# A change to a kernel

A Trainium2 kernel in raw Bass. Each change is traced through the code before it is run; then its result is given, and at the end why.

## The inputs

From the reference program:

~~~python
kernel_name = 'mk_xattn_ffn_d2_seqx_r8_ad4d0c'
~~~

The reference program's inputs, by name, type and shape:

~~~text
x: float32 [2, 512, 128]
ctx_1024: float32 [2, 77, 128]
mask_BxS2_bk0: bool [2, 77]
L0_xattn_Wq: float32 [128, 128]
L0_xattn_Wk: float32 [128, 128]
L0_xattn_Wv: float32 [128, 128]
L0_xattn_Wo: float32 [128, 128]
L0_ffn_W1: float32 [8, 512, 128]
L0_ffn_W2: float32 [8, 128, 512]
L0_ffn_Wr: float32 [8, 128]
L1_xattn_rms_scale: float32 [128]
L1_xattn_q_w: float32 [4, 128, 32]
L1_xattn_kv_w: float32 [2, 1, 128, 32]
L1_xattn_out_w: float32 [4, 32, 128]
L1_ffn_W: float32 [128, 128]
L1_ffn_Wp: float32 [32, 128]
L1_ffn_bp: float32 [32]
L1_ffn_sim: float32 [32, 4]
L1_ffn_temp: float32 [1]
L1_ffn_Wd0: float32 [1, 128]
L1_ffn_Wu0: float32 [128, 1]
L1_ffn_Wd1: float32 [2, 128]
L1_ffn_Wu1: float32 [128, 2]
L1_ffn_Wd2: float32 [4, 128]
L1_ffn_Wu2: float32 [128, 4]
L1_ffn_Wd3: float32 [8, 128]
L1_ffn_Wu3: float32 [128, 8]
~~~

## The kernel

This version passes the check below. Parts that the changes do not touch are left out, as marked.

~~~python
import concourse.bass as bass
from concourse import mybir
from contextlib import ExitStack
P = 128
B, S, D = 2, 512, 128
NT = S // P
TILES = B * NT
NQ, TQ = 4, 2
SQ = TQ * P
KC = 77
KCP = 80
H0, HD0 = 16, 8
GH = 4
G0 = H0 // GH
VS = GH * HD0
NB, BK = 3, 103
KB = (0, 103, 205)
H1, HD1 = 4, 32
E, F = 8, 512
FC = F // P
E1 = 4
RANKS = [1, 2, 4, 8]
RMAX = max(RANKS)
RSUM = E1 * RMAX
PROJ = 32
LAG = 4
NH = 6
NST = 4
NY = 3
PAIRS = FC // 2
UQ = E * PAIRS
UNITS = NQ * UQ
NEVER = -(2.0 ** 100)
CLAMP = 4.605170185988091
EULER = 2.718281828459045
def columns(*widths):
    out, at = {}, 0
    for name, n in widths:
        out[name] = slice(at, at + n)
        at += n
    return out, at
# ... lines 42 to 45 left out
W1, W1W = columns(("r", E), ("q", D), ("qrot", D), ("k", D), ("krot", D), ("v", HD1), ("o", D), ("rms", 1),
                  ("pd", PROJ + E1 + RSUM), ("base", D), ("up", D), ("bp", PROJ + E1), ("sim", E1 * PROJ), ("temp", 1))
def fused_layers(nc, x, ctx_nat, ctx_t, ctx_4, mask, c0, w0, c1, w1, up_w, down_w, out):
# ... lines 49 to 51 left out
    ALU = mybir.AluOpType
    ACT = mybir.ActivationFunctionType
    AX = mybir.AxisListType
    UH = NB * 2
    with ExitStack() as ctx:
        def sb(name, shape, dt=fp32):
            return ctx.enter_context(nc.sbuf_tensor(name, shape, dt))
        def sem(name):
            return ctx.enter_context(nc.semaphore(name))
        def sems(name, n=B):
            return [sem(f"{name}{k}") for k in range(n)]
        PS = ctx.enter_context(nc.psum_tensor("PS", [P, 8, 512], fp32))
# ... lines 64 to 67 left out
        X = sb("X", [P, TILES, D])
        Z = sb("Z", [P, TILES, D])
        stats = sb("stats", [P, TILES, 6]); mv = sb("mv", [P, TILES, 2])
        rstd = sb("rstd", [P, TILES]); ve = sb("ve", [P, TILES]); mhalf = sb("mhalf", [P, TILES]); one = sb("one", [P, 1])
        ZT = sb("ZT", [P, B * S])
# ... lines 73 to 98 left out
        OnT1, rs1, gdT = flat[:, 4 * SQ:5 * SQ], flat[:, 5 * SQ:6 * SQ], flat[0:RSUM, 6 * SQ:7 * SQ]
# ... lines 100 to 103 left out
        simn = sb("simn", [P, E1, PROJ]); sims = sb("sims", [P, E1]); tscale = sb("tscale", [P, 1])
        ld_x = sems("ld_x"); ld_id = sem("ld_id"); ld_ctx = sem("ld_ctx"); ld_ctx4 = sem("ld_ctx4"); ld_wk = sem("ld_wk"); ld_wq = sem("ld_wq"); ld_wvo = sem("ld_wvo")
        ld_c0 = sem("ld_c0"); ld_c1 = sem("ld_c1"); ld_w1 = sem("ld_w1"); ld_ctxn = sem("ld_ctxn")
        ld_mask = sem("ld_mask"); ld_up = sems("ld_up", NST); ld_down = sem("ld_down")
        dve_step = sem("dve_step"); pool_step = sem("pool_step")
        stats0_ok = sems("stats0_ok"); rstd0_ok = sems("rstd0_ok"); z0_ok = sems("z0_ok"); zt0_ps = sems("zt0_ps"); zt0_ok = sems("zt0_ok")
        stats_ok = sems("stats_ok", NQ); rstd_ok = sems("rstd_ok", NQ); z_ok = sems("z_ok", NQ); zt_ps = sems("zt_ps", NQ); zt_ok = sems("zt_ok", NQ); x_ok = sems("x_ok", NQ)
        warm_ok = sem("warm_ok"); consts = sem("consts"); idr_ok = sem("idr_ok"); kones = sem("kones")
        k_ps = sem("k_ps"); k_hi = sem("k_hi"); k2_ok = sem("k2_ok"); k_ok = sems("k_ok"); v_ps = sem("v_ps"); v_ok = sem("v_ok")
        q_ps = sems("q_ps"); q_hi = sems("q_hi"); q_raw = sem("q_raw"); q_ok = sems("q_ok")
        nat_ps = sem("nat_ps"); nat_max = sem("nat_max"); m_cat = sem("m_cat"); m_ps = sem("m_ps"); m_even = sem("m_even"); m_odd = sem("m_odd")
        sc_ps = sem("sc_ps"); exp_ok = sem("exp_ok"); pv_ok = sem("pv_ok")
        ont_ok = sem("ont_ok"); proj_ps = sem("proj_ps")
        w_hi = sem("w_hi"); w_up = sem("w_up"); z_hi = sems("z_hi", NQ); zsplit_ok = sems("zsplit_ok", NQ)
        lg_ps = sem("lg_ps"); lg_read = sem("lg_read"); margin = sem("margin"); gw_ok = sem("gw_ok")
        h_ps = sem("h_ps"); silu_ok = sem("silu_ok"); down_ok = sem("down_ok"); y_used = sem("y_used")
        c_ss = sem("c_ss"); c_rms = sem("c_rms"); mn_ok = sem("mn_ok"); mn_ps = sem("mn_ps"); mnt_ok = sem("mnt_ok")
        kv1_ps = sem("kv1_ps"); kv1_read = sem("kv1_read"); kb_ok = sem("kb_ok"); k1_ok = sem("k1_ok"); w1s_ok = sem("w1s_ok"); fill_ok = sem("fill_ok")
        q1_ps = sem("q1_ps"); q1_rot = sem("q1_rot"); q1_hi = sem("q1_hi"); q1_ok = sem("q1_ok")
        nat1_ps = sem("nat1_ps"); sub1_ok = sem("sub1_ok"); exp1_ok = sem("exp1_ok")
        tr1_ps = sem("tr1_ps"); pt1_ok = sem("pt1_ok"); pv1_ok = sem("pv1_ok")
        ont1_ok = sem("ont1_ok"); proj1_ps = sem("proj1_ps")
        sim_ss = sem("sim_ss"); sim_rn = sem("sim_rn"); g_ok = sem("g_ok"); wm_ps = sem("wm_ps"); wm_ok = sem("wm_ok"); base_ps = sem("base_ps"); t_min = sem("t_min"); t_exp = sem("t_exp")
        pd_ps = sem("pd_ps"); pss_ok = sem("pss_ok"); prn_ok = sem("prn_ok"); d_ok = sem("d_ok"); ex_ok = sem("ex_ok")
        gd_ok = sem("gd_ok"); gd_ps = sem("gd_ps"); gdt_ok = sem("gdt_ok"); f_ps = sem("f_ps")
        stored = sem("stored")
        x_d = x.rearrange("b (t p) d -> p (b t) d", p=P)
        out_d = out.rearrange("b (t p) d -> p (b t) d", p=P)
        QBANK = ((1, 2, 3, 4), (1, 2, 3, 1))
        TURN1 = (4, 5, 6, 7)
        OUT0 = (5, 5, 6, 7)
        TURN2 = (6, 6, 6, 0)
        QK = (7, 7, 7, 1)
        NAT1 = ((6, 7), (6, 7), (6, 7), (2, 3))
        PV1 = (6, 6, 6, 0)
        LASTPV = (0, 7)
        OUT1 = (7, 7, 7, 1)
        TURN3 = (5, 5, 5, 2)
        PD = (5, 5, 5, 3)
        GD = (5, 5, 6, 6)
        LAST = (5, 5, 5, 4)
        UP = (5, 5, 6, 7)
        ROUTES = (slice(0, 2), slice(2, 4), slice(4, 8))
        def quarter(q):
            return slice(q * TQ, (q + 1) * TQ)
        def columns_of(q):
            return slice(q * SQ, (q + 1) * SQ)
        def tiles(b):
            return slice(b * NT, (b + 1) * NT)
        def tokens(b):
            return slice(b * S, (b + 1) * S)
        block = ctx.enter_context(nc.Block())
        @block.sync
        def _(sp):
            def part(cols):
                return w0[:, cols]
            sp.dma_start(X[:, tiles(0), :], x_d[:, tiles(0), :]).then_inc(ld_x[0], 16)
            sp.dma_start(W0s[:, W0["q"]], part(W0["q"])).then_inc(ld_wq, 16)
            sp.dma_start(X[:, tiles(1), :], x_d[:, tiles(1), :]).then_inc(ld_x[1], 16)
            sp.dma_start(ctx4[:, :, :], ctx_4).then_inc(ld_ctx4, 16)
            sp.dma_start(W0s[:, W0["v"].start:W0["o"].stop], part(slice(W0["v"].start, W0["o"].stop))).then_inc(ld_wvo, 16)
            sp.dma_start(C1s[:, :], c1).then_inc(ld_c1, 16)
            sp.dma_start(W1s[:, :], w1).then_inc(ld_w1, 16)
            sp.dma_start(ctxn[:, :, :], ctx_nat).then_inc(ld_ctxn, 16)
            sp.dma_start(maskw[:, :], mask).then_inc(ld_mask, 16)
            for e in range(NST):
                sp.dma_start(Wst[:, e, :], up_w[e]).then_inc(ld_up[e], 16)
            for half in range(2):
                es = slice(half * E // 2, (half + 1) * E // 2)
                sp.dma_start(W2s[:, es, :, :], down_w[:, es, :, :]).then_inc(ld_down, 16)
            for e in range(NST, E):
                sp.wait_ge(w_up, e - NST + 1)
                sp.dma_start(Wst[:, e - NST, :], up_w[e]).then_inc(ld_up[e - NST], 16)
            for q in range(NQ):
                sp.wait_ge(x_ok[q], 3)
                sp.dma_start(out_d[:, quarter(q), :], X[:, quarter(q), :]).then_inc(stored, 16)
            sp.wait_ge(stored, 16 * NQ)
        @block.gpsimd
        def _(pool):
            def link(ins, count=[0]):
                count[0] += 1
                ins.then_inc(pool_step, 1)
                pool.wait_ge(pool_step, count[0])
            def inverse_root_first(b):
                pool.wait_ge(stats0_ok[b], 1)
                nc.gpsimd.tensor_tensor(rstd[:, tiles(b)], ve[:, tiles(b)], mhalf[:, tiles(b)], ALU.pow).then_inc(rstd0_ok[b], 1)
                pool.wait_ge(rstd0_ok[b], 1)
            def inverse_root(layer, q):
                pool.wait_ge(stats_ok[q], layer)
                nc.gpsimd.tensor_tensor(rstd[:, quarter(q)], ve[:, quarter(q)], mhalf[:, quarter(q)], ALU.pow).then_inc(rstd_ok[q], 1)
                pool.wait_ge(rstd_ok[q], layer)
            def split_weights(e):
                k = e % NST
                pool.wait_ge(ld_up[k], 16 * (e // NST + 1))
                nc.gpsimd.tensor_tensor(W1hi[:, e, :], Wst[:, k, :], one[:, :].broadcast_to([P, F]), ALU.mult).then_inc(w_hi, 1)
                pool.wait_ge(w_hi, e + 1)
                nc.gpsimd.tensor_tensor(W1lo[:, e, :], Wst[:, k, :], W1hi[:, e, :].bitcast(fp32), ALU.subtract).then_inc(w_up, 1)
                pool.wait_ge(w_up, e + 1)
            def proj_norms(q):
                pool.wait_ge(pss_ok, q + 1)
                nc.gpsimd.tensor_tensor(rn[:, quarter(q)], ss[:, quarter(q)], mhalf[:, quarter(q)], ALU.pow).then_inc(prn_ok, 1)
                pool.wait_ge(prn_ok, q + 1)
            def low_rank_power(q):
                pool.wait_ge(d_ok, q + 1)
                nc.gpsimd.tensor_tensor(ex[:, quarter(q), :], euler[:, :, :], ex[:, quarter(q), :], ALU.pow).then_inc(ex_ok, 1)
                pool.wait_ge(ex_ok, q + 1)
            link(nc.gpsimd.memset(mhalf[:, :], -0.5))
# ... lines 211 to 274 left out
        def _(act):
# ... lines 276 to 279 left out
            def copy(to, source):
                return nc.scalar.activation(to, source, ACT.Copy)
            def zt_first(b):
                act.wait_ge(zt0_ps[b], 1)
                copy(ZT[:, tokens(b)], PS[:, 0, :]).then_inc(zt0_ok[b], 1)
            def q_high(b, g):
                act.wait_ge(q_ps[b], g + 1)
                copy(Qaug[0:96, b, g, :], PS[0:96, QBANK[b][g], :]).then_inc(q_hi[b], 1)
                if b:
                    copy(H[32:64, g, :], PS[32:64, QBANK[b][g], :]).then_inc(q_raw, 1)
            def k_high(n):
                act.wait_ge(k_ps, n + 1)
                copy(K2[:, 2 * n:2 * n + 2, :, :].rearrange("p g b k -> p (g b k)"), PS[0:96, 6 + n, 0:2 * B * KC]).then_inc(k_hi, 1)
            def m_rows(b):
                act.wait_ge(m_ps, b + 1)
                for g in (0, 2):
                    copy(Qaug[96:P, b, g, :], PS[32 * g:32 * g + 32, 4, :]).then_inc(m_even, 1)
            def exps(b, u):
                n = UH * b + u
                act.wait_ge(sc_ps, n + 1)
                if b:
                    act.wait_ge(pv_ok, u // 2 + 1)
                bank = 2 * (n % 2)
                nc.scalar.activation(PT[:, u, :, :], PS[0:BK, bank:bank + 2, :], ACT.Exp,
                                     scale=float(HD0) ** -0.5).then_inc(exp_ok, 1)
            def z_split(q):
                act.wait_ge(zt_ps[q], 1)
                copy(Zhi[:, columns_of(q)], PS[:, TURN1[q], 0:SQ]).then_inc(z_hi[q], 1)
                copy(ZT[:, columns_of(q)], PS[:, TURN1[q], 0:SQ]).then_inc(zt_ok[q], 1)
            def key_ones(b):
                act.wait_ge(ld_c0, 16)
                copy(Kaug[96:P, b, :, :], C0s[96:P, C0["ones"]].unsqueeze(1).broadcast_to([32, G0, GH * KC])).then_inc(kones, 1)
# ... lines 312 to 331 left out
            def hidden(u):
                act.wait_ge(h_ps, u + 1)
                if u >= NH:
                    act.wait_ge(down_ok, u - NH + 1)
                nc.scalar.activation(H[:, u % NH, :], PS[:, u % 2, :], ACT.Silu).then_inc(silu_ok, 1)
            def half_tanh(n):
                act.wait_ge(margin, n + 1)
                nc.scalar.activation(gw[:, 0, ROUTES[n]], gw[:, 0, ROUTES[n]], ACT.Tanh, scale=0.5).then_inc(gw_ok, 1)
            def zt_copy(layer, q):
                act.wait_ge(zt_ps[q], layer)
                copy(ZT[:, columns_of(q)], PS[:, (TURN2, TURN3)[layer - 2][q], 0:SQ]).then_inc(zt_ok[q], 1)
            def q1_high(q):
                act.wait_ge(q1_rot, q + 1)
                copy(Q1hi[:, columns_of(q)], Qr[:, 0, :]).then_inc(q1_hi, 1)
            def exp1(q, t, n):
                act.wait_ge(rstd_ok[q], 2)
                for k in range(t, t + n):
                    act.wait_ge(sub1_ok, TQ * q + k + 1)
                    nc.scalar.activation(Pn1[:, k, :], Pn1[:, k, :], ACT.Exp, scale=rstd[:, q * TQ + k:q * TQ + k + 1]).then_inc(exp1_ok, 1)
            def turned_copy(q, t):
                act.wait_ge(tr1_ps, TQ * q + t + 1)
                if q:
                    act.wait_ge(pv1_ok, q)
                copy(PT1[:, :, t * P:(t + 1) * P], PS[0:KC, NAT1[q][t], :].rearrange("p (h n) -> p h n", h=H1)).then_inc(pt1_ok, 1)
            def low_rank_exp(q):
                act.wait_ge(d_ok, q + 1)
                nc.scalar.activation(ex[:, quarter(q), :], ex[:, quarter(q), :], ACT.Exp).then_inc(ex_ok, 1)
            def gated_down_copy(q):
                act.wait_ge(gd_ps, q + 1)
                copy(gdT, PS[0:RSUM, GD[q], 0:SQ]).then_inc(gdt_ok, 1)
            for u in range(UNITS):
                hidden(u)
# ... lines 364 to 381 left out
                if m >= 1:
                    if k == 5:
                        zt_copy(2, m - 1)
                    if k == 8:
                        q1_high(m - 1)
# ... lines 387 to 389 left out
                        turned_copy(m - 1, 0)
                        turned_copy(m - 1, 1)
                if m >= 2:
                    if k == 6:
                        zt_copy(3, m - 2)
                    if k == 13:
                        gated_down_copy(m - 2)
            nc.scalar.preload_act_table(ACT.Exp)
            zt_copy(2, 3)
            zt_copy(3, 2)
            exp1(3, 0, TQ)
            turned_copy(3, 0)
            turned_copy(3, 1)
            gated_down_copy(2)
            low_rank_exp(2)
            zt_copy(3, 3)
            low_rank_exp(3)
            gated_down_copy(3)
        @block.vector
        def _(dve):
            def link(ins, count=[0]):
                count[0] += 1
                ins.then_inc(dve_step, 1)
                dve.wait_ge(dve_step, count[0])
            def moments(span, layer, done):
                for t in range(span.start, span.stop):
                    last = nc.vector.bn_stats(stats[:, t, :], X[:, t, :])
                link(last)
                for t in range(span.start, span.stop):
                    last = nc.vector.bn_aggr(mv[:, t, :], stats[:, t, :])
                link(last)
                e1, e2 = 1e-5, 1e-6
                a, c = (HD1 * (1.0 + e2), HD1 * e1 * e2) if layer == 2 else (1.0, e1)
                nc.vector.tensor_scalar(ve[:, span], mv[:, span, 1], a, c, ALU.mult, ALU.add).then_inc(done, 1)
            def scaled(span, done):
                for t in range(span.start, span.stop):
                    last = nc.vector.tensor_scalar(Z[:, t, :], X[:, t, :], mv[:, t, 0:1], rstd[:, t:t + 1],
                                                   ALU.subtract, ALU.mult)
                last.then_inc(done, 1)
            def stats_first(b):
                dve.wait_ge(ld_x[b], 16)
                moments(tiles(b), 0, stats0_ok[b])
            def apply_first(b):
                dve.wait_ge(rstd0_ok[b], 1)
                scaled(tiles(b), z0_ok[b])
            def norm_stats(layer, q):
                if layer == 2:
                    dve.wait_ge(y_used, E * (q + 1))
                else:
                    dve.wait_ge(x_ok[q], 1 + layer // 3)
                moments(quarter(q), layer, stats_ok[q])
            def norm_apply(layer, q):
                dve.wait_ge(rstd_ok[q], layer)
                scaled(quarter(q), z_ok[q])
            def add_to_x(q, bank, at):
                nc.vector.tensor_tensor(X[:, quarter(q), :], PS[:, bank, at:at + SQ].rearrange("p (t d) -> p t d", d=D),
                                        X[:, quarter(q), :], ALU.add).then_inc(x_ok[q], 1)
            def k_low(n):
                dve.wait_ge(k_hi, n + 1)
                lo = K2[64:96, 2 * n:2 * n + 2, :, :].rearrange("p g b k -> p (g b k)")
                nc.vector.tensor_tensor(lo, PS[64:96, 6 + n, 0:2 * B * KC], lo.bitcast(fp32), ALU.subtract).then_inc(k2_ok, 1)
            def k_spread():
                dve.wait_ge(k2_ok, 2)
                dve.wait_ge(ld_c0, 16)
                nc.vector.tensor_tensor(Kaug[0:96, 0, :, :].rearrange("p g (i k) -> p g i k", i=GH), K2[:, :, 0, :].bitcast(fp32).unsqueeze(2).broadcast_to([96, G0, GH, KC]),
                                        C0s[0:96, C0["block"]].rearrange("p (i k) -> p i k", i=GH).unsqueeze(1).broadcast_to([96, G0, GH, KC]), ALU.mult).then_inc(k_ok[0], 1)
            def v_blocks(b):
                dve.wait_ge(v_ps, b + 1)
                nc.vector.tensor_tensor(V2[:, b, :, :, :], PS[0:BK, (0, 6)[b], 0:NB * D].rearrange("p (j g v) -> p j g v", j=NB, g=G0),
                                        C0s[0:BK, C0["vmask"]].rearrange("p (j v) -> p j v", j=NB).unsqueeze(2).broadcast_to([BK, NB, G0, VS]), ALU.mult).then_inc(v_ok, 1)
            def q_low(g):
                dve.wait_ge(q_hi[0], g + 1)
                lo = Qaug[32:64, 0, g, :]
                nc.vector.tensor_tensor(lo, PS[32:64, QBANK[0][g], :], lo.bitcast(fp32), ALU.subtract).then_inc(q_ok[0], 1)
            def nat_first(n):
                t, gp = n // 2, n % 2
                bank = (6, 4)[n % 2]
                dve.wait_ge(nat_ps, n + 1)
                nc.vector.tensor_reduce(negm[:, 0, t, 2 * gp:2 * gp + 2, :],
                                        PS[:, bank:bank + 2, 0:GH * KC].rearrange("p g (i k) -> p g i k", i=GH),
                                        AX.X, ALU.max, negate=True).then_inc(nat_max, 1)
            def nat_second(n):
                dve.wait_ge(nat_ps, 8 + n + 1)
                nc.vector.tensor_reduce(negm[:, 1, n // G0, n % G0, :], PS[:, 4 + n % 2, 0:GH * KC].rearrange("p (i k) -> p i k", i=GH),
                                        AX.X, ALU.max, negate=True).then_inc(nat_max, 1)
            def max_parts(b):
                dve.wait_ge(nat_max, (8, 24)[b])
                dve.wait_ge(consts, 1)
                parts = mcat[:, b, :, :].rearrange("p t (g c) -> p t g c", g=G0)
                link(nc.vector.tensor_copy(parts[:, :, :, 0:GH], negm[:, b, :, :, :]))
                nc.vector.tensor_tensor(parts[:, :, :, GH:2 * GH], negm[:, b, :, :, :], parts[:, :, :, 0:GH].bitcast(fp32), ALU.subtract).then_inc(m_cat, 1)
            def m_rows_odd(b):
                dve.wait_ge(m_ps, b + 1)
                for g in (1, 3):
                    nc.vector.tensor_copy(Qaug[96:P, b, g, :], PS[32 * g:32 * g + 32, 4, :]).then_inc(m_odd, 1)
            def normalise(q):
                dve.wait_ge(pv_ok, NB * (q // 2 + 1))
                if q >= 2:
                    dve.wait_ge(proj_ps, q - 1)
                half = slice(q % 2 * SQ, (q % 2 + 1) * SQ)
                link(nc.vector.reciprocal(rsum[:, half], PS[:, 7, half]))
                nc.vector.tensor_tensor(OnT[:, half], PS[:, 6, half], rsum[:, half], ALU.mult).then_inc(ont_ok, 1)
            def z_low(q):
                dve.wait_ge(z_hi[q], 1)
                dve.wait_ge(zt_ok[q], 1)
                nc.vector.tensor_tensor(Zlo[:, columns_of(q)], ZT[:, columns_of(q)], Zhi[:, columns_of(q)].bitcast(fp32),
                                        ALU.subtract).then_inc(zsplit_ok[q], 1)
            def first_residual(q):
                dve.wait_ge(proj_ps, q + 1)
                add_to_x(q, OUT0[q], (q == 1) * SQ)
            def centre_weights():
                dve.wait_ge(wm_ps, 1)
                for n, cols in enumerate((slice(W1["q"].start, W1["qrot"].stop), slice(W1["pd"].start, W1["base"].stop))):
                    width = cols.stop - cols.start
                    last = nc.vector.tensor_tensor(W1s[:, cols], W1s[:, cols], PS[:, 5, n * 2 * D:n * 2 * D + width], ALU.subtract)
                last.then_inc(wm_ok, 1)
            def context_norms():
                dve.wait_ge(ld_ctxn, 16)
                link(nc.vector.tensor_tensor(mn[:, :, :], ctxn[:, :, :], ctxn[:, :, :], ALU.mult))
                link(nc.vector.reduce_sum(cstat[:, :], mn[:, :, :], AX.X))
                nc.vector.tensor_scalar(cstat[:, :], cstat[:, :], 1.0 / D, 1e-6, ALU.mult, ALU.add).then_inc(c_ss, 1)
            def temperature():
                dve.wait_ge(ld_w1, 16)
                nc.vector.tensor_scalar_min(tscale[:, :], W1s[:, W1["temp"]], CLAMP).then_inc(t_min, 1)
            def weights_second():
                dve.wait_ge(ld_w1, 16)
                sim = W1s[:, W1["sim"]].rearrange("p (e n) -> p e n", e=E1)
                link(nc.vector.tensor_tensor(simq[:, :, :], sim, sim, ALU.mult))
                link(nc.vector.reduce_sum(sims[:, :], simq[:, :, :], AX.X))
                nc.vector.tensor_scalar_max(sims[:, :], sims[:, :], 1e-24).then_inc(sim_ss, 1)
                link(nc.vector.tensor_scalar_add(W1s[:, W1["rms"]], W1s[:, W1["rms"]], 1.0))
                weights = W1s[:, W1["q"].start:W1["v"].stop]
                nc.vector.tensor_scalar(weights, weights, W1s[:, W1["rms"]], None, ALU.mult).then_inc(w1s_ok, 1)
            def mask_rows():
                dve.wait_ge(ld_mask, 16)
                link(nc.vector.tensor_copy(keep[:, :, :], maskw[:, :].bitcast(u8).rearrange("p (b k) -> p b k", b=B)[:, :, 0:KC]))
                link(nc.vector.memset(onesf[:, :], 1.0))
                link(nc.vector.tensor_copy(onesr[0:1, :], onesf[:, :]))
                nc.vector.tensor_scalar(fill[0:1, :, :].rearrange("p b (i k) -> p b i k", i=H1), keep[:, :, :].unsqueeze(2).broadcast_to([1, B, H1, KC]),
                                        -1.0, -NEVER, ALU.add, ALU.mult).then_inc(fill_ok, 1)
            def context_rows():
                dve.wait_ge(c_rms, 1)
                for b in range(B):
                    last = nc.vector.tensor_scalar(mn[:, b, :], ctxn[:, b, :], crms[:, b:b + 1], None, ALU.mult)
                last.then_inc(mn_ok, 1)
            def prepare_keys():
                dve.wait_ge(kv1_ps, 1)
                nc.vector.tensor_copy(V1[:, :, :], PS[0:KC, 5, 2 * B * KC:2 * B * KC + B * HD1].rearrange("p (b d) -> p b d", b=B))
                dve.wait_ge(ld_c1, 16)
                for n, table in enumerate(("kcos", "ksin")):
                    last = nc.vector.tensor_tensor(Kr[:, n, :, :], PS[:, 5, n * B * KC:(n + 1) * B * KC].rearrange("p (b k) -> p b k", b=B),
                                                   C1s[:, C1[table]].unsqueeze(1).broadcast_to([P, B, KC]), ALU.mult)
                last.then_inc(kv1_read, 1)
            def directions():
                dve.wait_ge(sim_rn, 1)
                dve.wait_ge(t_exp, 1)
                dve.wait_ge(wm_ok, 1)
                link(nc.vector.tensor_scalar(sims[:, :], sims[:, :], tscale[:, :], None, ALU.mult))
                link(nc.vector.tensor_tensor(simn[:, :, :], W1s[:, W1["sim"]].rearrange("p (e n) -> p e n", e=E1),
                                             sims[:, :].unsqueeze(2).broadcast_to([P, E1, PROJ]), ALU.mult))
                start = W1["pd"].start
                link(nc.vector.tensor_tensor(simq[:, :, :], W1s[:, start:start + PROJ].unsqueeze(1).broadcast_to([P, E1, PROJ]), simn[:, :, :], ALU.mult))
                link(nc.vector.reduce_sum(W1s[:, start + PROJ:start + PROJ + E1], simq[:, :, :], AX.X))
                link(nc.vector.tensor_tensor(simq[:, :, :], W1s[:, W1["bp"].start:W1["bp"].start + PROJ].unsqueeze(1).broadcast_to([P, E1, PROJ]), simn[:, :, :], ALU.mult))
                nc.vector.reduce_sum(W1s[:, W1["bp"].stop - E1:W1["bp"].stop], simq[:, :, :], AX.X).then_inc(g_ok, 1)
            nc.vector.memset(warm[:, :].bitcast(fp32), 0.0).then_inc(warm_ok, 1)
            stats_first(0)
# ... lines 557 to 589 left out
            def logits_copy(n):
                dve.wait_ge(lg_ps, n + 1)
                ts = ROUTES[n]
                nc.vector.tensor_copy(Lg[:, ts, :], PS[:, 5, 0:(ts.stop - ts.start) * E].rearrange("p (t e) -> p t e", e=E)).then_inc(lg_read, 1)
                dve.wait_ge(lg_read, n + 1)
# ... lines 595 to 597 left out
                def bc(ap):
                    return ap.unsqueeze(2).broadcast_to([P, nt, E])
# ... lines 600 to 609 left out
            def weigh(n):
                ts = ROUTES[n]
                def bc(ap):
                    return ap.unsqueeze(2).broadcast_to([P, ts.stop - ts.start, E])
                dve.wait_ge(gw_ok, n + 1)
                nc.vector.tensor_scalar(gw[:, 1, ts], gw[:, 0, ts], -0.5, 0.5, ALU.mult, ALU.add)
                link(nc.vector.tensor_scalar(gw[:, 0, ts], gw[:, 0, ts], 0.5, 0.5, ALU.mult, ALU.add))
                g = gate[:, ts, :]
                nc.vector.tensor_tensor(g, pick[:, 0, ts, :], bc(gw[:, 0, ts]), ALU.mult)
                link(nc.vector.tensor_tensor(tie[:, ts, :], pick[:, 1, ts, :], bc(gw[:, 1, ts]), ALU.mult))
                link(nc.vector.tensor_tensor(g, g, tie[:, ts, :], ALU.add))
            def gated(n):
                q, e = n // E, n % E
                dve.wait_ge(down_ok, PAIRS * (n + 1))
                if n:
                    dve.wait_ge(y_used, n)
                for k in range(TQ):
                    t = q * TQ + k
                    last = nc.vector.scalar_tensor_tensor(X[:, t, :], PS[:, 2 + n % NY, k * P:(k + 1) * P], gate[:, t, e:e + 1], X[:, t, :],
                                                          ALU.mult, ALU.add)
                last.then_inc(y_used, 1)
            def rotate(q):
                dve.wait_ge(q1_ps, q + 1)
                at = q % 2 * S
                link(nc.vector.tensor_tensor(Qr[:, :, :].rearrange("p n s -> p (n s)"), PS[:, QK[q], :], C1s[:, C1["rope"].start + at:C1["rope"].start + at + S], ALU.mult))
                nc.vector.tensor_tensor(Qr[:, 0, :], Qr[:, 0, :], Qr[:, 1, :], ALU.add).then_inc(q1_rot, 1)
            def q1_low(q):
                dve.wait_ge(q1_hi, q + 1)
                nc.vector.tensor_tensor(Q1lo[:, columns_of(q)], Qr[:, 0, :], Q1hi[:, columns_of(q)].bitcast(fp32), ALU.subtract).then_inc(q1_ok, 1)
            def subtract_max(q, t):
                dve.wait_ge(nat1_ps, TQ * q + t + 1)
                if q:
                    dve.wait_ge(tr1_ps, TQ * q)
                got = PS[:, NAT1[q][t], 0:H1 * KC].rearrange("p (i k) -> p i k", i=H1)
                most = mx1[:, TQ * q + t, :]
                link(nc.vector.tensor_reduce(most, got, AX.X, ALU.max))
                nc.vector.tensor_tensor(Pn1[:, t, :].rearrange("p (i k) -> p i k", i=H1), got,
                                        most.unsqueeze(2).broadcast_to([P, H1, KC]), ALU.subtract).then_inc(sub1_ok, 1)
            def normalise1(q):
                dve.wait_ge(pv1_ok, q + 1)
                if q:
                    dve.wait_ge(proj1_ps, q)
                link(nc.vector.reciprocal(rs1, PS[:, PV1[q], SQ:2 * SQ]))
                nc.vector.tensor_tensor(OnT1, PS[:, PV1[q], 0:SQ], rs1, ALU.mult).then_inc(ont1_ok, 1)
            def last_normalise(t):
                dve.wait_ge(pv1_ok, 3 + t + 1)
                if t == 0:
                    dve.wait_ge(proj1_ps, 3)
                at = slice(t * P, (t + 1) * P)
                link(nc.vector.reciprocal(rs1[:, at], PS[:, LASTPV[t], SQ + t * P:SQ + (t + 1) * P]))
                nc.vector.tensor_tensor(OnT1[:, at], PS[:, LASTPV[t], at], rs1[:, at], ALU.mult).then_inc(ont1_ok, 1)
            def residual1(q):
                dve.wait_ge(proj1_ps, (q + 1, 5)[q // 3])
                add_to_x(q, OUT1[q], 0)
            def bc4(ap):
                return ap.unsqueeze(2).broadcast_to([P, TQ, E1])
            def projected(q):
                w = PROJ + RSUM + E1
                if q < NQ - 1:
                    return PS[:, PD[q], 0:TQ * (w + D)].rearrange("p (t c) -> p t c", t=TQ)
                return PS[:, PD[q], SQ:SQ + TQ * w].rearrange("p (t c) -> p t c", t=TQ)
            def lengths(q):
                dve.wait_ge(pd_ps, q + 1)
                ts = quarter(q)
                dve.wait_ge(rstd_ok[q], 3)
                dve.wait_ge(g_ok, 1)
                for k in range(TQ):
                    t = q * TQ + k
                    last = nc.vector.scalar_tensor_tensor(pj[:, t, :], projected(q)[:, k, 0:PROJ + E1], rstd[:, t:t + 1], W1s[:, W1["bp"]], ALU.mult, ALU.add)
                link(last)
                link(nc.vector.tensor_tensor(sq[:, :, :], pj[:, ts, 0:PROJ], pj[:, ts, 0:PROJ], ALU.mult))
                link(nc.vector.reduce_sum(ss[:, ts], sq[:, :, :], AX.X))
                nc.vector.tensor_scalar_max(ss[:, ts], ss[:, ts], 1e-24).then_inc(pss_ok, 1)
            def choose_one(q):
                ts = quarter(q)
                link(nc.vector.reduce_max(mx[:, ts], lg[:, ts, :], AX.X))
                nc.vector.tensor_tensor(ex[:, ts, :], lg[:, ts, :], bc4(mx[:, ts]), ALU.subtract)
                link(nc.vector.tensor_tensor(eq[:, ts, :], lg[:, ts, :], bc4(mx[:, ts]), ALU.is_equal))
                link(nc.vector.tensor_tensor(eq[:, ts, :], eq[:, ts, :], C1s[:, C1["tie4"]].unsqueeze(1).broadcast_to([P, TQ, E1]), ALU.mult))
                link(nc.vector.reduce_max(mx[:, ts], eq[:, ts, :], AX.X))
                link(nc.vector.tensor_tensor(eq[:, ts, :], eq[:, ts, :], bc4(mx[:, ts]), ALU.is_equal))
                nc.vector.tensor_tensor(dn[:, ts, :].rearrange("p t (e r) -> p t e r", e=E1),
                                        projected(q)[:, :, PROJ + E1:PROJ + E1 + RSUM].rearrange("p t (e r) -> p t e r", e=E1),
                                        eq[:, ts, :].unsqueeze(3).broadcast_to([P, TQ, E1, RMAX]), ALU.mult).then_inc(gd_ok, 1)
            def margins(q):
                ts = quarter(q)
                dve.wait_ge(gd_ok, q + 1)
                dve.wait_ge(prn_ok, q + 1)
                nc.vector.tensor_tensor(ex[:, ts, :], ex[:, ts, :], bc4(rn[:, ts]), ALU.mult).then_inc(d_ok, 1)
            def weights_one(q):
                ts = quarter(q)
                dve.wait_ge(ex_ok, q + 1)
                link(nc.vector.reduce_sum(lw[:, ts], ex[:, ts, :], AX.X))
                link(nc.vector.reciprocal(lw[:, ts], lw[:, ts]))
                link(nc.vector.tensor_tensor(lw[:, ts], lw[:, ts], rstd[:, ts], ALU.mult))
            def base_residual(q):
                if q < NQ - 1:
                    dve.wait_ge(pd_ps, q + 1)
                    dve.wait_ge(rstd_ok[q], 3)
                else:
                    dve.wait_ge(base_ps, 1)
                for k in range(TQ):
                    t = q * TQ + k
                    row = projected(q)[:, k, PROJ + RSUM + E1:] if q < NQ - 1 else PS[:, LAST[q], k * P:(k + 1) * P]
                    last = nc.vector.scalar_tensor_tensor(X[:, t, :], row, rstd[:, t:t + 1], X[:, t, :], ALU.mult, ALU.add)
                link(last)
            def finish(q):
                dve.wait_ge(f_ps, q + 1)
                for k in range(TQ):
                    t = q * TQ + k
                    last = nc.vector.scalar_tensor_tensor(X[:, t, :], PS[:, UP[q], k * P:(k + 1) * P], lw[:, t:t + 1], X[:, t, :],
                                                          ALU.mult, ALU.add)
                last.then_inc(x_ok[q], 1)
            norm_apply(1, 1)
            logits_copy(0)
# ... lines 725 to 773 left out
            for m in range(2, NQ):
# ... lines 775 to 793 left out
                gated(E * m + 5)
                finish(r)
                gated(E * m + 6)
                normalise1(p)
            gated(E * NQ - 1)
            residual1(2)
            norm_stats(3, 2)
            norm_stats(2, 3)
            rotate(3)
            lengths(2)
            subtract_max(3, 0)
            subtract_max(3, 1)
            choose_one(2)
            margins(2)
            base_residual(2)
            last_normalise(0)
            last_normalise(1)
            weights_one(2)
            residual1(3)
            norm_stats(3, 3)
            finish(2)
            lengths(3)
            choose_one(3)
            margins(3)
            base_residual(3)
            weights_one(3)
            finish(3)
        @block.tensor
        def _(pe):
            def transposes_first(b):
                pe.wait_ge(z0_ok[b], 1)
                for t in range(NT):
                    last = nc.tensor.transpose(PS[:, 0, t * P:(t + 1) * P], Z[:, b * NT + t, :], ident)
                last.then_inc(zt0_ps[b], 1)
            def transposes(layer, q):
                if layer == 1:
                    pe.wait_ge(z_ok[q], 1)
                elif layer == 2:
                    pe.wait_ge(y_used, E * (q + 1))
                else:
                    pe.wait_ge(x_ok[q], 2)
                bank = (TURN1, TURN2, TURN3)[layer - 1][q]
                if layer == 1 and q == 1:
                    pe.wait_ge(lg_read, 1)
                if layer == 1 and q == 0:
                    pe.wait_ge(m_even, 4)
                    pe.wait_ge(m_odd, 4)
                if layer == 2 and q == 0:
                    pe.wait_ge(z_hi[2], 1)
                    pe.wait_ge(zt_ok[2], 1)
                if layer == 2 and 1 <= q < 3:
                    pe.wait_ge(ont1_ok, q)
                if layer == 3 and 1 <= q < 3:
                    pe.wait_ge(x_ok[q - 1], 3)
                if layer == 3 and q == 0:
                    pe.wait_ge(lg_read, 3)
                for t in range(TQ):
                    last = nc.tensor.transpose(PS[:, bank, t * P:(t + 1) * P], (Z if layer == 1 else X)[:, q * TQ + t, :], ident)
                last.then_inc(zt_ps[q], 1)
            def idle_turns(n, bank):
                for _ in range(n):
                    nc.tensor.matmul(PS[:, bank, :], warm[:, 0:P], warm[:, :], start=True, stop=True)
            def q_proj(b, g):
                pe.wait_ge(zt0_ok[b], 1)
                if b:
                    pe.wait_ge(q_ok[0], g + 1)
                    if g == 3:
                        pe.wait_ge(q_raw, 1)
                nc.tensor.matmul(PS[0:96, QBANK[b][g], :], W0s[:, W0["q"]][:, 96 * g:96 * g + 96],
                                 ZT[:, tokens(b)], start=True, stop=True).then_inc(q_ps[b], 1)
            def nat_first(n):
                t, gp = n // 2, n % 2
# ... lines 866 to 876 left out
            def nat_second(n):
                t, g = n // G0, n % G0
                if n == 0:
                    pe.wait_ge(k_ok[1], 1)
                    pe.wait_ge(q_ok[1], G0)
                    pe.wait_ge(m_even, 2)
                    pe.wait_ge(m_odd, 2)
                if n >= 2:
                    pe.wait_ge(nat_max, 8 + n - 1)
                nc.tensor.matmul(PS[:, 4 + n % 2, 0:GH * KC], Qaug[0:96, 1, g, t * P:(t + 1) * P],
                                 Kaug[0:96, 1, g, :], start=True, stop=True).then_inc(nat_ps, 1)
            def max_rows(b):
                pe.wait_ge(m_cat, b + 1)
                pe.wait_ge(idr_ok, 1)
                for t in range(NT):
                    last = nc.tensor.matmul(PS[:, 4, t * P:(t + 1) * P], mcat[:, b, t, :], identr[:, :], start=True, stop=True)
                last.then_inc(m_ps, 1)
            def v_proj(b):
                if b == 0:
                    pe.wait_ge(zt0_ok[1], 1)
                    pe.wait_ge(ld_wvo, 16)
                    pe.wait_ge(ld_ctx4, 16)
                else:
                    pe.wait_ge(nat_max, 7)
                for j in range(NB):
                    last = nc.tensor.matmul(PS[0:BK, (0, 6)[b], j * D:(j + 1) * D], ctx4[:, b, KB[j]:KB[j] + BK], W0s[:, W0["v"]],
                                            start=True, stop=True)
                last.then_inc(v_ps, 1)
# ... lines 905 to 921 left out
            def weighted_values(b, j):
                pe.wait_ge(exp_ok, UH * b + 2 * j + 2)
                if j == 0:
                    pe.wait_ge(v_ok, 2)
                    if b:
                        pe.wait_ge(ont_ok, 2)
                for g in range(G0):
                    nc.tensor.matmul(PS[VS * g:VS * (g + 1), 6, :], V2[:, b, j, g, :], PT[:, 2 * j + g // 2, g % 2, :],
                                     start=(j == 0), stop=(j == NB - 1))
            def sums(b, j):
                for g in range(G0):
                    last = nc.tensor.matmul(PS[VS * g:VS * (g + 1), 7, :], C0s[0:BK, C0["vmask"].start + j * VS:C0["vmask"].start + (j + 1) * VS],
                                            PT[:, 2 * j + g // 2, g % 2, :], start=(j == 0), stop=(j == NB - 1))
                last.then_inc(pv_ok, 1)
            def values(b, j):
                weighted_values(b, j)
                sums(b, j)
            def out_proj(q):
                pe.wait_ge(ont_ok, (q + 1, 4)[q // 2])
                if q == 1:
                    pe.wait_ge(x_ok[0], 1)
                for t in range(TQ):
                    c = (q == 1) * SQ + t * P
                    last = nc.tensor.matmul(PS[:, OUT0[q], c:c + P], OnT[:, (q % 2 * TQ + t) * P:(q % 2 * TQ + t + 1) * P], W0s[:, W0["o"]],
                                            start=True, stop=True)
                last.then_inc(proj_ps, 1)
            def router(n):
                ts = ROUTES[n]
                for q in range(ts.start // TQ, ts.stop // TQ):
                    pe.wait_ge(zt_ok[q], 1)
                for k in range(ts.stop - ts.start):
                    t = ts.start + k
                    last = nc.tensor.matmul(PS[:, 5, k * E:(k + 1) * E], ZT[:, t * P:(t + 1) * P], W1s[:, W1["r"]], start=True, stop=True)
                last.then_inc(lg_ps, 1)
            def turned_context():
                pe.wait_ge(mn_ok, 1)
                for b in range(B):
                    last = nc.tensor.transpose(PS[:, 5, b * KC:(b + 1) * KC], mn[:, b, :], ident[0:KC, 0:KC])
                last.then_inc(mn_ps, 1)
            def context_keys():
                pe.wait_ge(w1s_ok, 1)
                pe.wait_ge(mnt_ok, 1)
                for n, name in enumerate(("k", "krot")):
                    nc.tensor.matmul(PS[:, 5, n * B * KC:(n + 1) * B * KC], W1s[:, W1[name]], mnT[:, :, :].rearrange("p b k -> p (b k)"), start=True, stop=True)
                at = 2 * B * KC
                for b in range(B):
                    last = nc.tensor.matmul(PS[0:KC, 5, at + b * HD1:at + (b + 1) * HD1], mnT[:, b, :], W1s[:, W1["v"]], start=True, stop=True)
                last.then_inc(kv1_ps, 1)
            def weight_means():
                pe.wait_ge(w1s_ok, 1)
                pe.wait_ge(consts, 1)
                pe.wait_ge(kv1_read, 1)
                for n, cols in enumerate((slice(W1["q"].start, W1["qrot"].stop), slice(W1["pd"].start, W1["base"].stop))):
                    width = cols.stop - cols.start
                    last = nc.tensor.matmul(PS[:, 5, n * 2 * D:n * 2 * D + width], mean[:, :], W1s[:, cols], start=True, stop=True)
                last.then_inc(wm_ps, 1)
# ... lines 978 to 1070 left out
            def down(u):
                n, e, pair = u // PAIRS, u % UQ // PAIRS, u % PAIRS
                pe.wait_ge(silu_ok, u + 1)
                if pair == 0 and n >= NY:
                    pe.wait_ge(y_used, n - NY + 1)
                for i in range(2):
                    for t in range(TQ):
                        last = nc.tensor.matmul(PS[:, 2 + n % NY, t * P:(t + 1) * P], H[:, u % NH, i * SQ + t * P:i * SQ + (t + 1) * P], W2s[:, e, 2 * pair + i, :],
                                                start=(pair == 0 and i == 0 and t == 0), stop=(pair == PAIRS - 1 and i == 1 and t == TQ - 1))
                last.then_inc(down_ok, 1)
            def q1_proj(q):
                pe.wait_ge(zt_ok[q], 2)
                pe.wait_ge(wm_ok, 1)
                if 1 <= q < 3:
                    pe.wait_ge(x_ok[q - 1], 2)
                for n, name in enumerate(("q", "qrot")):
                    last = nc.tensor.matmul(PS[:, QK[q], n * SQ:(n + 1) * SQ], W1s[:, W1[name]], ZT[:, columns_of(q)], start=True, stop=True)
                last.then_inc(q1_ps, 1)
            def nat1(q):
# ... lines 1090 to 1096 left out
                for t in range(TQ):
# ... lines 1098 to 1103 left out
                    else:
                        nc.tensor.matmul(to, Qr[:, 0, t * P:(t + 1) * P], Kb[:, b, :, :].rearrange("p i k -> p (i k)"), start=True, stop=False)
                    nc.tensor.matmul(to, onesr[:, :], fill[:, b, :], start=False, stop=True).then_inc(nat1_ps, 1)
            def turn(q, t):
                pe.wait_ge(exp1_ok, TQ * q + t + 1)
                for h in range(H1):
                    last = nc.tensor.transpose(PS[0:KC, NAT1[q][t], h * P:(h + 1) * P], Pn1[:, t, h * KC:(h + 1) * KC], ident)
                last.then_inc(tr1_ps, 1)
            def values1(q):
                pe.wait_ge(pt1_ok, TQ * (q + 1))
                for column in range(2):
                    for h in range(H1):
                        last = nc.tensor.matmul(PS[HD1 * h:HD1 * (h + 1), PV1[q], column * SQ:(column + 1) * SQ], (V1[:, q // 2, :], ones1[:, :])[column], PT1[:, h, :],
                                                start=True, stop=True)
                last.then_inc(pv1_ok, 1)
            def last_values(t):
                pe.wait_ge(pt1_ok, TQ * 3 + t + 1)
                for column in range(2):
                    for h in range(H1):
                        last = nc.tensor.matmul(PS[HD1 * h:HD1 * (h + 1), LASTPV[t], column * SQ + t * P:column * SQ + (t + 1) * P],
                                                (V1[:, 1, :], ones1[:, :])[column], PT1[:, h, t * P:(t + 1) * P], start=True, stop=True)
                last.then_inc(pv1_ok, 1)
            def last_out1(t):
                pe.wait_ge(ont1_ok, 3 + t + 1)
                nc.tensor.matmul(PS[:, OUT1[3], t * P:(t + 1) * P], OnT1[:, t * P:(t + 1) * P], W1s[:, W1["o"]], start=True, stop=True).then_inc(proj1_ps, 1)
            def out1_proj(q):
                pe.wait_ge(ont1_ok, q + 1)
                for t in range(TQ):
                    last = nc.tensor.matmul(PS[:, OUT1[q], t * P:(t + 1) * P], OnT1[:, t * P:(t + 1) * P], W1s[:, W1["o"]], start=True, stop=True)
                last.then_inc(proj1_ps, 1)
            def projections(q):
                pe.wait_ge(zt_ok[q], 3)
                pe.wait_ge(g_ok, 1)
                w, at, cols = PROJ + RSUM + E1, SQ, W1["pd"]
                if q < NQ - 1:
                    w, at, cols = w + D, 0, slice(W1["pd"].start, W1["base"].stop)
                for t in range(TQ):
                    last = nc.tensor.matmul(PS[:, PD[q], at + t * w:at + (t + 1) * w], ZT[:, q * SQ + t * P:q * SQ + (t + 1) * P], W1s[:, cols], start=True, stop=True)
                last.then_inc(pd_ps, 1)
            def gated_down_rows(q):
                pe.wait_ge(gd_ok, q + 1)
                for t in range(TQ):
                    last = nc.tensor.transpose(PS[0:RSUM, GD[q], t * P:(t + 1) * P], dn[:, q * TQ + t, :], ident)
                last.then_inc(gd_ps, 1)
            def base_product(q):
                for t in range(TQ):
                    last = nc.tensor.matmul(PS[:, LAST[q], t * P:(t + 1) * P], ZT[:, q * SQ + t * P:q * SQ + (t + 1) * P], W1s[:, W1["base"]], start=True, stop=True)
                last.then_inc(base_ps, 1)
            def last_product(q):
                pe.wait_ge(gdt_ok, q + 1)
                for t in range(TQ):
                    last = nc.tensor.matmul(PS[:, UP[q], t * P:(t + 1) * P], gdT[:, t * P:(t + 1) * P], W1s[0:RSUM, W1["up"]], start=True, stop=True)
                last.then_inc(f_ps, 1)
            def keep_clock(n, bank=4):
                for _ in range(n):
                    nc.tensor.matmul(PS[:, bank, :], identr[:, :], W1hi[:, 0, :], start=True, stop=True)
# ... lines 1160 to 1219 left out
            transposes(3, 2)
            q1_proj(3)
            projections(2)
            keep_clock(1)
            nat1(3)
            keep_clock(4)
            turn(3, 0)
            turn(3, 1)
            last_values(0)
            last_values(1)
            gated_down_rows(2)
            keep_clock(2)
            last_out1(0)
            last_product(2)
            last_out1(1)
            keep_clock(2)
            transposes(3, 3)
            keep_clock(2)
            projections(3)
            base_product(3)
            keep_clock(6, 1)
            gated_down_rows(3)
            last_product(3)
def kernel(**inputs):
    import numpy as np
    import concourse.bacc as bacc
    from concourse.bass_utils import run_bass_kernel_spmd as run
    a = {k: np.asarray(v) for k, v in inputs.items()}
    f4 = np.float32
    def pack(cols, width, **parts):
        out = np.zeros((P, width), f4)
        for name, (row, part) in parts.items():
            out[row:row + part.shape[0], cols[name]] = part
        return out
    row = np.arange(P)
    def block_mask(rows, per, heads):
        m = np.zeros((rows, heads, KC), f4)
        m[np.arange(rows), (np.arange(rows) // per) % heads, :] = 1
        return m.reshape(rows, -1)
# ... lines 1259 to 1271 left out
    def rope(pos):
        rad = pos.astype(f4)[None, :] / timescale[:, None]
        sin, cos = np.sin(rad), np.cos(rad)
        return np.tile(np.concatenate([cos, cos]), (H1, 1)), np.tile(np.concatenate([-sin, sin]), (H1, 1))
# ... lines 1276 to 1278 left out
    c1 = pack(C1, C1W, rope=(0, rope_q), kcos=(0, kcos), ksin=(0, ksin), block=(0, block_mask(P, HD1, H1)),
              tie8=(0, np.tile(np.arange(E, 0, -1, dtype=f4), (P, 1))), tie4=(0, np.tile(np.arange(E1, 0, -1, dtype=f4), (P, 1))))
    def thrice(w):
        w = w.T.reshape(D, G0, 1, GH * HD0)
        return np.broadcast_to(w, (D, G0, 3, GH * HD0)).reshape(D, -1)
# ... lines 1284 to 1292 left out
    w1 = pack(W1, W1W, r=(0, a["L0_ffn_Wr"].T), q=(0, qw.reshape(D, -1)), qrot=(0, qw[:, :, swap].reshape(D, -1)),
              k=(0, np.tile(kw, (1, H1))), krot=(0, np.tile(kw[:, swap], (1, H1))), v=(0, a["L1_xattn_kv_w"][1, 0]),
              o=(0, a["L1_xattn_out_w"].reshape(D, D)), rms=(0, a["L1_xattn_rms_scale"][:, None]),
              pd=(0, np.concatenate([a["L1_ffn_Wp"].T, np.zeros((D, E1), f4), downs], 1)), base=(0, a["L1_ffn_W"].T), up=(0, ups),
              bp=(0, np.tile(np.concatenate([a["L1_ffn_bp"], np.zeros(E1, f4)]), (P, 1))), sim=(0, np.tile(a["L1_ffn_sim"].T.reshape(1, -1), (P, 1))),
              temp=(0, np.tile(a["L1_ffn_temp"], (P, 1))))
# ... lines 1299 to 1302 left out
    arrays = {
        "x": a["x"], "ctx_nat": a["ctx_1024"].transpose(1, 0, 2), "ctx_t": a["ctx_1024"].transpose(2, 0, 1).reshape(D, B * KC),
        "ctx_4": np.tile(a["ctx_1024"].transpose(2, 0, 1), (1, 1, GH)),
# ... lines 1306 to 1310 left out
    args = [nc.dram_tensor(n, v.shape, mybir.dt.from_np(v.dtype), kind="ExternalInput").ap() for n, v in arrays.items()]
    args.append(nc.dram_tensor("out", (B, S, D), mybir.dt.float32, kind="ExternalOutput").ap())
# ... lines 1313 to 1315 left out
~~~

## The check

Each version is built for the chip and then run in the instruction-level simulator with its race detector on. The run must end, and the outputs must be finite and agree with the reference within bounds. A version can fail by a data race, a semaphore race, a deadlock, NaN or inf, wrong values, a read of memory that it has not written, or a refusal by the build. The simulator fills memory that was never written with NaN and refuses most reads of bytes that still belong to an earlier tile.

## Change 1, to the kernel above

~~~diff
--- before.py
+++ after.py
@@ -122,7 +122,7 @@
         q1_ps = sem("q1_ps"); q1_rot = sem("q1_rot"); q1_hi = sem("q1_hi"); q1_ok = sem("q1_ok")
         nat1_ps = sem("nat1_ps"); sub1_ok = sem("sub1_ok"); exp1_ok = sem("exp1_ok")
         tr1_ps = sem("tr1_ps"); pt1_ok = sem("pt1_ok"); pv1_ok = sem("pv1_ok")
-        ont1_ok = sem("ont1_ok"); proj1_ps = sem("proj1_ps")
+        ont1_ok = sem("ont1_ok"); proj1_ps = sem("proj1_ps"); turned_ps = sem("turned_ps")
         sim_ss = sem("sim_ss"); sim_rn = sem("sim_rn"); g_ok = sem("g_ok"); wm_ps = sem("wm_ps"); wm_ok = sem("wm_ok"); base_ps = sem("base_ps"); t_min = sem("t_min"); t_exp = sem("t_exp")
         pd_ps = sem("pd_ps"); pss_ok = sem("pss_ok"); prn_ok = sem("prn_ok"); d_ok = sem("d_ok"); ex_ok = sem("ex_ok")
         gd_ok = sem("gd_ok"); gd_ps = sem("gd_ps"); gdt_ok = sem("gdt_ok"); f_ps = sem("f_ps")
@@ -137,10 +137,11 @@
         NAT1 = ((6, 7), (6, 7), (6, 7), (2, 3))
         PV1 = (6, 6, 6, 0)
         LASTPV = (0, 7)
+        LASTOUT, TURNEDOUT = (1, 5), 2
         OUT1 = (7, 7, 7, 1)
         TURN3 = (5, 5, 5, 2)
         PD = (5, 5, 5, 3)
-        GD = (5, 5, 6, 6)
+        GD = (5, 5, 6, 0)
         LAST = (5, 5, 5, 4)
         UP = (5, 5, 6, 7)
         ROUTES = (slice(0, 2), slice(2, 4), slice(4, 8))
@@ -175,7 +176,7 @@
                 sp.wait_ge(w_up, e - NST + 1)
                 sp.dma_start(Wst[:, e - NST, :], up_w[e]).then_inc(ld_up[e - NST], 16)
             for q in range(NQ):
-                sp.wait_ge(x_ok[q], 3)
+                sp.wait_ge(x_ok[q], (3, 2)[q // 3])
                 sp.dma_start(out_d[:, quarter(q), :], X[:, quarter(q), :]).then_inc(stored, 16)
             sp.wait_ge(stored, 16 * NQ)
         @block.gpsimd
@@ -402,7 +403,6 @@
             turned_copy(3, 1)
             gated_down_copy(2)
             low_rank_exp(2)
-            zt_copy(3, 3)
             low_rank_exp(3)
             gated_down_copy(3)
         @block.vector
@@ -659,8 +659,23 @@
                 link(nc.vector.reciprocal(rs1[:, at], PS[:, LASTPV[t], SQ + t * P:SQ + (t + 1) * P]))
                 nc.vector.tensor_tensor(OnT1[:, at], PS[:, LASTPV[t], at], rs1[:, at], ALU.mult).then_inc(ont1_ok, 1)
             def residual1(q):
-                dve.wait_ge(proj1_ps, (q + 1, 5)[q // 3])
+                dve.wait_ge(proj1_ps, q + 1)
                 add_to_x(q, OUT1[q], 0)
+            def last_residual(t):
+                dve.wait_ge(proj1_ps, 3 + t + 1)
+                k = 3 * TQ + t
+                add = nc.vector.tensor_tensor(X[:, k, :], PS[:, LASTOUT[t], 0:P], X[:, k, :], ALU.add)
+                link(add)
+                return nc.vector.bn_stats(stats[:, k, :], X[:, k, :])
+            def last_stats(stat):
+                link(stat)
+                for t in range(3 * TQ, 4 * TQ):
+                    last = nc.vector.bn_aggr(mv[:, t, :], stats[:, t, :])
+                link(last)
+                nc.vector.tensor_scalar(ve[:, quarter(3)], mv[:, quarter(3), 1], 1.0, 1e-5, ALU.mult, ALU.add).then_inc(stats_ok[3], 1)
+            def turned_residual():
+                dve.wait_ge(turned_ps, TQ)
+                nc.vector.tensor_tensor(ZT[:, columns_of(3)], PS[:, TURNEDOUT, 0:SQ], ZT[:, columns_of(3)], ALU.add).then_inc(zt_ok[3], 1)
             def bc4(ap):
                 return ap.unsqueeze(2).broadcast_to([P, TQ, E1])
             def projected(q):
@@ -808,14 +823,15 @@
             base_residual(2)
             last_normalise(0)
             last_normalise(1)
+            last_residual(0)
+            last_stats(last_residual(1))
+            turned_residual()
             weights_one(2)
-            residual1(3)
-            norm_stats(3, 3)
-            finish(2)
             lengths(3)
             choose_one(3)
             margins(3)
             base_residual(3)
+            finish(2)
             weights_one(3)
             finish(3)
         @block.tensor
@@ -1125,7 +1141,8 @@
                 last.then_inc(pv1_ok, 1)
             def last_out1(t):
                 pe.wait_ge(ont1_ok, 3 + t + 1)
-                nc.tensor.matmul(PS[:, OUT1[3], t * P:(t + 1) * P], OnT1[:, t * P:(t + 1) * P], W1s[:, W1["o"]], start=True, stop=True).then_inc(proj1_ps, 1)
+                nc.tensor.matmul(PS[:, LASTOUT[t], 0:P], OnT1[:, t * P:(t + 1) * P], W1s[:, W1["o"]], start=True, stop=True).then_inc(proj1_ps, 1)
+                nc.tensor.matmul(PS[:, TURNEDOUT, t * P:(t + 1) * P], W1s[:, W1["o"]], OnT1[:, t * P:(t + 1) * P], start=True, stop=True).then_inc(turned_ps, 1)
             def out1_proj(q):
                 pe.wait_ge(ont1_ok, q + 1)
                 for t in range(TQ):
@@ -1232,9 +1249,7 @@
             last_out1(0)
             last_product(2)
             last_out1(1)
-            keep_clock(2)
-            transposes(3, 3)
-            keep_clock(2)
+            keep_clock(4)
             projections(3)
             base_product(3)
             keep_clock(6, 1)
~~~

### Trace

**Step 1. The diff in order.**
- Adds semaphore `turned_ps`.
- Adds `LASTOUT = (1, 5)`, `TURNEDOUT = 2`; `GD[3]` moves from bank 6 to 0.
- SP's threshold on `x_ok[3]` drops from 3 to 2.
- ACT loses `zt_copy(3, 3)`.
- DVE: `residual1` waits q+1; new `last_residual`, `last_stats`, `turned_residual` touch X tiles 6 and 7, `stats`, `mv`, `ve`, ZT columns 768:1024, banks 1, 5, 2, `stats_ok[3]`, `zt_ok[3]`.
- DVE tail: new calls replace `residual1(3)` and `norm_stats(3, 3)`; `finish(2)` moves behind `base_residual(3)`.
- PE `last_out1(t)`: natural product to bank `LASTOUT[t]`, turned product to bank 2.
- PE tail: `transposes(3, 3)` goes; `keep_clock(4)` stays.

**Step 2. Is the turned product the right value?** The matmul page gives `lhsT.T @ rhs`. With lhsT `W1s[:, W1["o"]]` (128 x 128) and rhs `OnT1[:, t*P:(t+1)*P]`, the result is [D, token], the transpose of the natural product. ZT columns of quarter 3 hold X transposed: `transposes(2, 3)` picks `(Z if layer == 1 else X)` after `y_used` 32, and `zt_copy(2, 3)` copies it. No printed line changes X tiles 6 and 7 between that and `last_residual`. The sum is the transpose of the new X, which `transposes(3, 3)` used to make. Both destination columns t*128 fill 0:256, and `PS[:, TURNEDOUT, 0:SQ]` reads exactly those.

**Step 3. `zt_ok[3]`.** Increments: `z_split(3)` to 1, `zt_copy(2, 3)` to 2, `turned_residual` to 3; `projections(3)` waits 3. Could the DVE increment overtake ACT's second? `turned_residual` waits `turned_ps` 2, raised by PE matmuls that follow `q1_proj(3)`, which waits `zt_ok[3]` 2. The chain orders them. The same chain closes the DVE write of ZT against the PE read in `q1_proj(3)`: the Trainium skill's TensorE page states that matmuls start and end in program order. ACT's write of ZT also precedes DVE's read along it.

**Step 4. `x_ok[3]`.** Increments are now `first_residual(3)` to 1 and `finish(3)` to 2. SP's `(3, 2)[q // 3]` gives 3, 3, 3, 2. The waits removed with the blocks are `x_ok[3]` 2 in `norm_stats(3, 3)` and in `transposes(3, 3)`, and `zt_ps[3]` 3 in `zt_copy(3, 3)`. Other printed waits on quarter 3 need only 1 (`norm_stats(1, 3)`). PE's `x_ok[q - 1]` waits are limited to q < 3. `x_ok[2]` still reaches 3 in `finish(2)`.

**Step 5. DVE dependences.** `last_residual(0)` waits `proj1_ps` 4, adds to X tile 6, and `link(add)` holds the queue before `bn_stats` reads it. Trip 1 waits 5, adds to tile 7, links again, and its `bn_stats` is returned. `last_stats` links that one. Is tile 6's `bn_stats` covered? It carries no increment, but the linked add of tile 7 follows it and then the linked `bn_stats`, and the ScalarE/VectorE queues are strict FIFO, with intervening instructions between it and its reader. `bn_aggr` is linked before `ve`. Constants 1.0 and 1e-5 match layer 3. `stats_ok[3]` reaches 3 for `inverse_root(3, 3)`; `ve` and `rstd` of layer 2 were last used before `exp1(3)`, upstream of `pv1_ok` 4. `base_residual(3)` reads linked X, and `lengths(3)` already waited `rstd_ok[3]` 3. Each new tensor_tensor has one PSUM input.

**Step 6. Bank 1.** `rotate(3)` read it before scores of quarter 3 existed, so `last_out1(0)` is later. `keep_clock(6, 1)` overwrites it: does `last_residual(0)` still read? `projections(3)` ahead of it waits `zt_ok[3]` 3, raised after the linked adds. Ordered.

**Step 7. Bank 5.** `projections(2)` filled 2 x 196 = 392 columns, read by `lengths(2)`, `choose_one(2)` and `base_residual(2)`. `last_out1(1)` waits `ont1_ok` 5, raised by `last_normalise(1)`, which follows `base_residual(2)` and its `link(last)`. Closed. During `last_residual(1)` PE writes banks 2 and 4 only.

**Step 8. Bank 2.** `turn(3, 0)` used it and `turned_copy(3, 0)` read it, giving `pt1_ok` 7; `last_values(0)` waits 7 before `last_out1(0)`. DVE reads only after both turned products. No accumulation group is open, so `start=True` clears nothing needed.

**Step 9. Banks 0, 6 and 7.** `finish(2)` now reads bank 6 late; the old `GD[3]` of 6 would have been overwritten under it, but it is 0. Bank 0's last reader is `last_normalise(0)`, ordered by `ont1_ok` 4 and later by `gd_ok` 4. `last_product(3)` writes bank 7, last read by `last_normalise(1)`. `gdT` is rewritten only after `gd_ps` 4, behind `last_product(2)` on PE. Bank 3 for `projections(3)` follows `pt1_ok` 8; bank 4 is free of keep_clock writes after `base_product(3)`.

**Step 10. Can the tail stall?** DVE: `last_normalise` raises `ont1_ok` 4 and 5; PE meets `gdt_ok` 3 between its `last_out1` calls, supplied by ACT's `gated_down_copy(2)` on `gd_ps` 3, whose `gd_ok` 3 is earlier. `weights_one(2)` needs `ex_ok` 3 from `low_rank_exp(2)`, whose `d_ok` 3 came from `margins(2)`. Then `turned_ps` 2, `zt_ok[3]` 3, `pd_ps` 4, `gd_ok` 4, `d_ok` 4, `ex_ok` 4, `gdt_ok` 4, `f_ps` 4. `finish(2)` needs `f_ps` 3, already given. No cycle. Pool's call order is left out, but DVE still raises `pss_ok` 3, `stats_ok[3]` 3, `pss_ok` 4 in the old order.

**Step 11. Build.** The declared semaphores come to roughly 150, below the 256 on the core, of which some are reserved. No SBUF is added. Dtypes of OnT1 and W1s were already paired in one matmul; swapping roles keeps 128 stationary columns and 128 moving ones.

**Step 12. Weighing.** No fault was found. The riskiest new access is DVE's in-place update of ZT columns 768:1024, closed by `dve.wait_ge(turned_ps, TQ)` behind `q1_proj(3)` on PE; next is bank 5, closed by `pe.wait_ge(ont1_ok, 3 + t + 1)`. The forecast is a pass.

Verdict before the run: it passes the check (chance of passing: 91 in 100).

### Result

The version passed the check. It also gave the right result on a Trainium2 chip.

## Why change 1 passed

A near version failed with a data race:

~~~text
PsumBankConflict: PSUM bank conflict (core 0): DVE READ(PS) and the earlier PE WRITE(PS) both use PSUM bank 6, partitions 0-31, and nothing orders them: the earlier instruction is PE instruction #1012 and engine DVE is only synchronized with PE instructions through #1004.
Prior Instruction I-2770 :  PE Matmult out=[dt.float32@PS_set+3200:[[4096, 32], [1, 128]]] in=[dt.float32@C0s_set:[[840, 128], [1, 128]], dt.float32@dn_set+224:[[256, 128], [1, 32]]] start_tensor_calc=True stop_tensor_calc=True is_transpose=True tile_size=(128, 32) tile_position=(0, 0)  update:S[gd_ps]++1
[cut]
~~~

From that version to this one:

~~~diff
--- before.py
+++ after.py
@@ -142,5 +142,5 @@
         TURN3 = (5, 5, 5, 2)
         PD = (5, 5, 5, 3)
-        GD = (5, 5, 6, 6)
+        GD = (5, 5, 6, 0)
         LAST = (5, 5, 5, 4)
         UP = (5, 5, 6, 7)
~~~

The easiest break is bank 6. The change moves `finish(2)` behind `base_residual(3)`, and `finish(2)` reads `PS[:, UP[q], ...]` with `UP[2]` = 6. On PE, `gated_down_rows(3)` waits only for `gd_ok` 4, which `choose_one(3)` raises before `finish(2)`. The transposes and that read are therefore unordered, so they must use different banks. `GD = (5, 5, 6, 0)` provides this. Bank 0's last reader, `last_normalise(0)`, is already closed by the `ont1_ok` 4 wait in `last_out1(0)`.

The near version kept `GD[3]` = 6. Its message names a PE transpose from `dn_set+224` (tile 7, 7 x 32) to `PS_set+3200`, which is 6 x 512 + 128: the second transpose of `gated_down_rows(3)`. The DVE read is likely `finish(2)`, since the message gives no DVE instruction. DVE is synchronized only through #1004, likely the last `base_product(3)` matmul: six `keep_clock` matmuls and two transposes lead to #1012.

The deciding rule, that two engines may not use one PSUM bank and quadrant unordered, comes from the message and from the Trainium skill's PSUM page. The kernel before the change also had 6 there; its `finish(2)` stood before `lengths(3)` and `choose_one(3)`, so `gd_ok` 4 followed the read in DVE order. The passing version also ran correctly on the chip; the near version on a chip is not run.

The trace in hindsight. The forecast was right. Step 9 decided it: it saw that `finish(2)` reads bank 6 late and that an old `GD[3]` of 6 "would have been overwritten under it", which is the near version's message. Step 5 has one false clause: "`ve` and `rstd` of layer 2 were last used before `exp1(3)`". `exp1(3, 0, TQ)` itself reads `rstd` as its scale; both of its activations precede `turned_copy(3, 0)` on ACT and so lie upstream of `pv1_ok` 4, so the conclusion stands. The pass settles Step 10's doubt about Pool's left-out call order as far as stalling goes, and Step 11's build question.

To carry over. When a PSUM read is moved later on its engine, list the other engine's writes to that bank whose waits are met by instructions now ahead of the read, and check that each goes to another bank or waits for the read.
